# A change to a kernel

A Trainium2 kernel in raw Bass. Each change is traced through the code before it is run; then its result is given, and at the end why.

## The inputs

From the reference program:

~~~python
kernel_name = 'mk_adaln_d1_jaxref_r8_71baa8'
_drawn_inputs = setup_inputs
def setup_inputs(seed: int=0):
    np.random.seed(seed)
    _w = jnp.asarray
    def _L0_attn_setup():
        import jax, jax.numpy as jnp
        import numpy as np
        HIDDEN = 256
        KEY = 256
        EPS = 1e-05
        key = jax.random.key(seed)
        k1, k2, k3 = jax.random.split(key, 3)
        B, S = (4, 256)
        x = jax.random.normal(k1, (B, S, HIDDEN), dtype=jnp.float32)
        bq = 1.0 / np.sqrt(HIDDEN)
        qkv = jax.random.uniform(k2, (HIDDEN, KEY * 3), minval=-bq, maxval=bq, dtype=jnp.float32)
        bo = 1.0 / np.sqrt(KEY)
        o_proj = jax.random.uniform(k3, (KEY, HIDDEN), minval=-bo, maxval=bo, dtype=jnp.float32)
        gamma = jnp.ones((HIDDEN,), dtype=jnp.float32)
        beta = jnp.zeros((HIDDEN,), dtype=jnp.float32)
        return {'x': x, 'qkv': qkv, 'o_proj': o_proj, 'gamma': gamma, 'beta': beta}
    _L0_attn_in = _L0_attn_setup()
    def _L0_ffn_setup():
        import jax, jax.numpy as jnp
        import numpy as np
        TOP_K = 4
        key = jax.random.key(seed)
        ks = jax.random.split(key, 8)
        B, S, D, E, H, HS = (2, 256, 256, 16, 128, 512)
        scaled = lambda k, shape, fan: jax.random.normal(k, shape, jnp.float32) * fan ** (-0.5)
        return {'x': jax.random.normal(ks[0], (B, S, D), jnp.float32), 'w_router': scaled(ks[1], (D, E), D), 'we1': scaled(ks[2], (E, D, H), D), 'we3': scaled(ks[3], (E, D, H), D), 'we2': scaled(ks[4], (E, H, D), H), 'ws1': scaled(ks[5], (D, HS), D), 'ws3': scaled(ks[6], (D, HS), D), 'ws2': scaled(ks[7], (HS, D), HS)}
    _L0_ffn_in = _L0_ffn_setup()
    _L0_c = _w((lambda *s: np.random.randn(*s).astype(np.float32) * 0.05)(2, 256))
    _L0_wmod = _w((lambda *s: np.random.randn(*s).astype(np.float32) * 0.05)(256, 6 * 256) * 256 ** (-0.5))
    _d = {'L0_attn_x': _L0_attn_in['x'], 'L0_attn_qkv': _L0_attn_in['qkv'], 'L0_attn_o_proj': _L0_attn_in['o_proj'], 'L0_attn_gamma': _L0_attn_in['gamma'], 'L0_attn_beta': _L0_attn_in['beta'], 'L0_ffn_w_router': _L0_ffn_in['w_router'], 'L0_ffn_we1': _L0_ffn_in['we1'], 'L0_ffn_we3': _L0_ffn_in['we3'], 'L0_ffn_we2': _L0_ffn_in['we2'], 'L0_ffn_ws1': _L0_ffn_in['ws1'], 'L0_ffn_ws3': _L0_ffn_in['ws3'], 'L0_ffn_ws2': _L0_ffn_in['ws2'], 'L0_c': _L0_c, 'L0_wmod': _L0_wmod}
    _x0 = _d['L0_attn_x']
    _d['L0_attn_x'] = jax.random.normal(jax.random.fold_in(jax.random.key(seed), 1), (2, 1024, 256), dtype=_x0.dtype)
    del _x0
    return _d
def setup_inputs(seed=0):
    import zlib
    import numpy as np
    out = dict(_drawn_inputs(seed))
    spreads = {'L0_attn_gamma': (1.0, 0.6), 'L0_attn_beta': (0.0, 0.8)}
    factors = {'L0_attn_qkv': 5.127,
     'L0_attn_o_proj': 5.288,
     'L0_ffn_w_router': 3.585,
     'L0_ffn_we1': 3.366,
     'L0_ffn_we3': 3.273,
     'L0_ffn_we2': 3.227,
     'L0_ffn_ws1': 7.321,
     'L0_ffn_ws3': 6.899,
     'L0_ffn_ws2': 6.845}
    for name, (base, spread) in spreads.items():
        noise = np.random.default_rng([zlib.crc32(name.encode()), seed]).standard_normal(out[name].shape)
        drawn = base * np.exp(spread * noise) if base else spread * noise
        out[name] = jnp.asarray(drawn.astype(out[name].dtype))
    for name, factor in factors.items():
        out[name] = (out[name] * factor).astype(out[name].dtype)
    return out
~~~

## The kernel

This version passes the check below. Parts that the changes do not touch are left out, as marked.

~~~python
from contextlib import ExitStack
import concourse.bass as bass
from concourse import mybir
F32 = mybir.dt.float32
F32R = mybir.dt.float32r
I32 = mybir.dt.int32
U32 = mybir.dt.uint32
ALU = mybir.AluOpType
ACT = mybir.ActivationFunctionType
AX = mybir.AxisListType
PE_ENGINE, SP_ENGINE = mybir.EngineType.PE, mybir.EngineType.SP
P = 128
D = 256
DC = D // P
B, S = 2, 1024
T = B * S
NT = S // P
# ... lines 18 to 20 left out
H = 128
HS = 512
SH = HS // H
EX = SH + E
TB = 512
NB = T // TB
# ... lines 27 to 41 left out
CAP = T
XG_ROWS = E * CAP + P
NTL = (T * TOPK - E) // P + E + 1
NPAIR = NTL // 2
UNITS_SH = NB * SH
RING = 4
Y_ROWS = T * (1 + TOPK) + 2 * RING * P
LOADS = ((0, 4), (7, 12), (4, 7), (12, 16))
LOAD_OF = {e: n for n, (first, end) in enumerate(LOADS) for e in range(first, end)}
def tiles_of(n):
    return range(1 if n == NPAIR - 1 else 2)
def loads_of(n):
    return sum(len(tiles_of(m)) for m in range(n % RING, n + 1, RING))
def products(n):
    return sum(1 + len(tiles_of(m)) for m in range(n + 1))
HALVES = 2 * NB
ADDED_BY_POOL = HALVES - 2
KEPT = 4
TAIL = 3
def slot_of(t):
    return t if t < KEY_SLOTS else t - KEY_SLOTS
def key_runs(first, end):
    runs = []
    for t in range(first, end):
        if runs and slot_of(t) == runs[-1][1] + runs[-1][2]:
            runs[-1][2] += 1
        else:
            runs.append([t - first, slot_of(t), 1])
    return runs
def units_of(t):
    row, i = divmod(t, NT)
    first = row * UNITS + (i if i < BT else BT + 2 * (i - BT))
    return [(first + n // BT, n, min(BT, i + 1 - n)) for n in range(0, i + 1, BT)]
UNITS = BT + 2 * (NT - BT)
PT_RING = 3
def tile_of_unit(u):
    row, v = divmod(u, UNITS)
    return row * NT + (v if v < BT else BT + (v - BT) // 2)
GROUPS = ((0, 3), (3, 6), (6, 9), (9, 12), (12, 16))
NG = len(GROUPS)
def group_of(t):
    return next(g for g, (first, end) in enumerate(GROUPS) if first <= t < end)
def tiles_in(g):
    return GROUPS[g][1] - GROUPS[g][0]
SENDS = {s: 4 for s in range(8, 17)}
RANKED_AT = (6, 9, 12, 15)
def norms_of(s):
    if s < 0:
        return [[(n, t)] for n, t in ((1, s + 5), (2, s + 4)) if t >= 0]
    later = ((1, s + 4), (2, s + 3)) if s > 0 else ()
    group = [(n, t) for n, t in (*later, (3, s - 2)) if 0 <= t < TILES]
    return [group] if group else []
POWERS = {}
for _group in (g for s in range(FIRST, LAST + 2) for g in norms_of(s)):
    _count = len(set(POWERS.values())) + 1
    for _norm in _group:
        POWERS[_norm] = _count
# ... lines 99 to 105 stand in the diff
    yb = nc.dram_tensor("y_rows", (Y_ROWS, D), F32, kind="Internal").ap()
    ctx = ExitStack()
    with ctx:
        def sem(name):
            return ctx.enter_context(nc.semaphore(name))
        ORIGIN = (nc.sbuf_base + 31) // 32 * 32
        A, Bq, C, X1, HR = 0, 15360, 32768, 40960, 45056
        MISC = 49664
        free = [MISC]
        def at(name, where, shape, dt=F32):
            return nc.alloc_sbuf_tensor_at(name, list(shape), dt, offset=ORIGIN + 4 * where)
        def sb(name, shape, dt=F32):
            n = 1
            for m in shape[1:]:
                n *= m
            where = free[0]
            free[0] += (n + 7) // 8 * 8
            return at(name, where, shape, dt)
        w_raw_s = at("w_raw_shared", A, [P, SH, WX])
        w_lo_s = at("w_lo_shared", A, [P, SH, WX], F32R)
        w_hi_s = at("w_hi_shared", A + 3072, [P, SH, WX], F32R)
        w_raw_r = at("w_raw_routed", A + 6144, [P, E, WX])
        w_lo_r = at("w_lo_routed", A + 6144, [P, E, WX], F32R)
        qkv_sb = at("qkv_sb", A, [P, DC, 3 * D])
        o_sb = at("o_sb", A + 1536, [P, DC, D])
        wmod_sb = at("wmod_sb", A + 2048, [P, DC, 6 * D])
        wT_sb = at("wT_sb", A + 5120, [P, 3, DC, D])
        x_in = at("x_in", A + 6656, [P, 4, D])
        h = at("h", A + 7680, [P, 2, D])
        xn = at("xn", A + 8192, [P, 2, D])
        xf = at("xf", A + 8704, [P, 2, DC, P])
        probs = at("probs", A + 9216, [P, 2, S])
        mod_a = at("mod_a", A + 11264, [P, B, 3 * D])
        SCR = A + 13824
        gate_tmp = at("gate_tmp", SCR, [P, B, D])
        silu_b = at("silu_b", SCR + 512, [P, B, DC, P])
        mask_raw = at("mask_raw", SCR + 1280, [P, P])
        rpool = at("rpool", Bq, [P, 17408], F32R)
        w_hi_r = at("w_hi_routed", Bq + 3072, [P, E, WX], F32R)
        act_g = at("act_g", Bq + 15360, [P, KEPT, TB])
        act_t = at("act_t", HR, [P, KEPT, TB])
        assert KEPT * TB <= RING * 2 * D
        def unit(n):
            first = 2 * (n % 2) if n < AHEAD else (6, 0, 2)[(n - AHEAD) % TAIL]
            return first, (act_g if n < UNITS_SH - KEPT else act_t)[:, n % KEPT, :]
        h2T_hi = at("h2T_hi", C, [P, NB, DC, TB], F32R)
        h2T_lo = at("h2T_lo", C + 4096, [P, NB, DC, TB], F32R)
        xT_hi = at("xT_hi", C, [P, 2, 2, DC, P], F32R)
        gT_hi = at("gT_hi", C + 1024, [P, 2, 2, P], F32R)
        r_silu = at("r_silu", C + 1536, [P, 2, 2, H])
        xT_lo = at("xT_lo", C + 4096, [P, 2, 2, DC, P], F32R)
        gT_lo = at("gT_lo", C + 5120, [P, 2, 2, P], F32R)
        r_g = at("r_g", C + 5632, [P, 2, 2, H])
        x1 = at("x1", X1, [P, TILES, D])
        hrow = at("hrow", HR, [P, TILES, ROW])
        hrow_i = hrow[:].bitcast(I32)
        empty = at("empty", HR + (TILES - 1) * ROW, [P, ROW])
# ... lines 163 to 171 left out
        earlier = sb("earlier", [P, P])
# ... lines 173 to 206 left out
        before = sb("before", [P, E, BT])
# ... lines 208 to 242 left out
        ps = ctx.enter_context(nc.psum_tensor("ps", [P, 8, BANK], F32))
# ... lines 244 to 292 left out
        s_ab, s_y, s_silu, s_g, s_gated, s_shared = (sem(n) for n in (
# ... lines 294 to 297 left out
        s_rxT, s_rxhi, s_rxlo, s_rgu, s_rsilu, s_rg, s_rgT, s_rghi, s_rglo, s_rdown, s_ry = (sem("r_" + n) for n in (
            "xT", "xhi", "xlo", "gate_up", "silu", "g", "gT", "ghi", "glo", "down", "y"))
# ... lines 300 to 316 left out
        def _(sp):
# ... lines 318 to 393 left out
            for j in range(HALVES):
# ... lines 395 to 404 left out
        def _(pool):
# ... lines 406 to 502 left out
            pool.wait_ge(s_shared, UNITS_FIRST // SH)
# ... lines 504 to 508 left out
        def _(act):
# ... lines 510 to 537 left out
            nc.scalar.activation(wqk_hi, ps[:, 6, :].rearrange("p (c d) -> p c d", c=DC), ACT.Copy,
                                 scale=D ** -0.5).then_inc(s_wqk_hi, 1)
# ... lines 540 to 561 left out
            def silu_step(n):
                bank, whole = unit(n)
                act.wait_ge(s_ab, n + 1)
                if n < KEPT:
                    done(act, "vq", TILES - 1)
                elif n < UNITS_SH - KEPT:
                    act.wait_ge(s_y, n - KEPT + 1)
                nc.scalar.activation(whole, ps[:, bank, :], ACT.Silu).then_inc(s_silu, 1)
# ... lines 570 to 573 left out
            def norm2(t):
# ... lines 575 to 578 left out
                nc.scalar.activation(hrow[:, t, 0:D], x1[:, t, :], ACT.Identity, scale=rstd[:, 2, j:j + 1],
                                     bias=shift[:, 2, t % 4:t % 4 + 1]).then_inc(tl["z2"], 1)
            def norm2_cols(t):
# ... lines 582 to 585 left out
                for c in range(DC):
                    last = nc.scalar.activation(h2f[:, t % 2, c, :], ps[:, Y0, c * P:(c + 1) * P], ACT.Identity,
                                                scale=mod_cols[:, t // NT, 1, c:c + 1],
# ... lines 589 to 598 left out
            for s in range(FIRST, LAST + 1):
# ... lines 600 to 618 left out
                if s == LAST:
                    router_exp(NG - 2)
                    load_table(ACT.Silu)
                    silu_step(0)
# ... lines 623 to 625 left out
                    if s - 5 >= 0 and s < LAST:
                        norm2_rows(s - 5)
                    norm2_hi(s - 4)
                t = s + 2
                if 0 <= t < TILES:
                    at = slot_of(t) * P
                    done(act, "xT", t)
                    if t == 0:
                        act.wait_ge(s_ld_cols, 32)
                    done(act, "xlo", t - 2)
                    for c in range(DC):
                        last = nc.scalar.activation(xf[:, t % 2, c, :], ps[:, Y0, c * P:(c + 1) * P], ACT.Identity,
                                                    scale=cols[:, 0, c:c + 1], bias=cols[:, 1, c:c + 1])
                    last.then_inc(tl["xf"], 1)
                    done(act, "xf", t)
                    if t >= KEY_SLOTS:
                        done(act, "scores", NT - 1)
                    nc.scalar.activation(xnT_hi[:, :, at:at + P], xf[:, t % 2, :, :], ACT.Copy
                                         ).then_inc(tl["xhi"], 1)
                t = s
                if 0 <= t < TILES:
                    done(act, "negmax", t)
                    if t >= 2:
                        done(act, "pT", units_of(t - 2)[-1][0])
                    done(act, "rinv", t - 4)
                    nc.scalar.activation(probs[:, t % 2, 0:(t % NT + 1) * P], score_banks(t), ACT.Exp,
                                         bias=negmax[:, t % 4:t % 4 + 1],
                                         accum_out=rowsum[:, t % 4:t % 4 + 1]).then_inc(tl["exp"], 1)
                t = s + 1
                if 0 <= t < TILES:
                    done(act, "vq", t)
                    done(act, "scores", t - 2)
                    if t >= KEY_SLOTS:
                        done(act, "pv", NT - 1)
                    nc.scalar.activation(vq(V_HI, Q_HI, t), ps[:, Y1, :].rearrange("p (two x) -> p two x", two=2),
                                         ACT.Copy).then_inc(tl["vqhi"], 1)
                if s == -2:
                    wvo_split(0)
                    gate_a_copy()
                    load_table(ACT.Exp)
                t = s + 3
                if 0 <= t < TILES:
                    done(act, "shift2", t)
                    done(act, "xT", t - 2)
                    nc.scalar.activation(xn[:, t % 2, :], h[:, t % 2, :], ACT.Identity,
                                         scale=rstd[:, 1, place_of(2, t):place_of(2, t) + 1], bias=shift[:, 1, t % 4:t % 4 + 1]
                                         ).then_inc(tl["xn"], 1)
                if s - 1 in RANKED_AT and s < LAST:
                    router_exp(RANKED_AT.index(s - 1))
                if 12 <= s < 12 + SH:
                    split_shared(s - 12)
            norm2(TILES - 2)
            norm2_cols(TILES - 3)
            norm2_rows(TILES - 4)
            silu_step(1)
            norm2(TILES - 1)
            norm2_cols(TILES - 2)
            norm2_rows(TILES - 3)
# ... lines 684 to 690 stand in the diff
                    norm2_rows(TILES - 2)
                    norm2_hi(TILES - 1)
                if n == 3:
                    norm2_rows(TILES - 1)
                if n == 2:
                    router_exp(NG - 1)
                    load_table(ACT.Silu)
                for e in splits.get(n, []):
                    split_routed(e)
            def x_hi(n):
                act.wait_ge(s_rxT, n + 1)
                if n >= 2:
                    act.wait_ge(s_rgu, n - 2 + 1)
                nc.scalar.activation(xT_hi[:, n % 2].rearrange("p i c t -> p (i c t)"), ps[:, 6 + n % 2, :], ACT.Copy
                                     ).then_inc(s_rxhi, 1)
            def g_rows_hi(n):
                act.wait_ge(s_rgT, n + 1)
                if n >= 2:
                    act.wait_ge(s_rdown, n - 2 + 1)
                nc.scalar.activation(gT_hi[:, n % 2].rearrange("p i t -> p (i t)"), ps[:, 2 + n % 2, 0:2 * P],
                                     ACT.Copy).then_inc(s_rghi, 1)
            def silu_rows(n):
                act.wait_ge(s_rgu, n + 1)
                if n >= 2:
                    act.wait_ge(s_rg, products(n - 2))
                nc.scalar.activation(r_silu[:, n % 2], ps[:, n % 2, :].rearrange("p (i w) -> p i w", i=2)[:, :, 0:H],
                                     ACT.Silu).then_inc(s_rsilu, 1)
            def y_rows(n):
                r = n % RING
                act.wait_ge(s_rdown, n + 1)
                if n >= RING:
                    act.wait_ge(s_back[r], 16 * loads_of(n - RING))
# ... lines 723 to 728 stand in the diff
                if n == 0:
                    x_hi(1)
                if n + 2 < NPAIR:
                    x_hi(n + 2)
                if 0 <= n - 1 < NPAIR:
                    g_rows_hi(n - 1)
                if SPLIT_FIRST + n < E:
                    split_routed(SPLIT_FIRST + n)
                if 0 <= n - 2:
                    y_rows(n - 2)
            for n in range(AHEAD, UNITS_SH):
                silu_step(n)
        @block.vector
        def _(dve):
            nc.vector.memset(silu_b[:], 1.0).then_inc(s_ones, 1)
            dve.wait_ge(s_ones, 1)
            dve.wait_ge(s_siluc, 1)
            for b in range(B):
                for c in range(DC):
                    nc.vector.tensor_scalar(silu_b[:, b, c, :], silu_b[:, b, c, :], silu_c[:, b, c:c + 1], None,
                                            ALU.mult).then_inc(s_silub, 1)
            dve.wait_ge(s_wt_mm, 2)
            nc.vector.tensor_copy(wT_sb[:, 1, :, :], ps[:, 7, :].rearrange("p (k c) -> p k c", k=DC)
                                  ).then_inc(s_wt_d, 1)
            def modulation1(b):
                dve.wait_ge(s_mod1_mm, b + 1)
                nc.vector.tensor_copy(mod_a[:, b, 0:D], ps[:, b, 0:D]).then_inc(s_mod1, 1)
                nc.vector.tensor_scalar(mod_a[:, b, D:2 * D], ps[:, b, D:2 * D], 1.0, None, ALU.add
                                        ).then_inc(s_mod1, 1)
            gates = [0]
            def gate(dst, src, tmp):
                def then(ins):
                    gates[0] += 1
                    ins.then_inc(s_gt, 1)
                then(nc.vector.tensor_scalar(tmp, src, 0.0, 2.0, ALU.is_ge, ALU.mult))
                if src is not dst:
                    then(nc.vector.tensor_copy(dst, src))
                dve.wait_ge(s_gt, gates[0])
                then(nc.vector.scalar_tensor_tensor(out=dst, in0=dst, scalar=-1.0, in1=dst, op0=ALU.mult,
                                                    op1=ALU.max))
                dve.wait_ge(s_gt, gates[0])
                then(nc.vector.tensor_scalar(dst, dst, GATE_FLOOR, None, ALU.max))
                dve.wait_ge(s_gt, gates[0])
                return nc.vector.scalar_tensor_tensor(out=dst, in0=tmp, scalar=-1.0, in1=dst, op0=ALU.add,
                                                      op1=ALU.mult)
            def gate_a(b):
                dst = mod_a[:, b, 2 * D:3 * D]
                if b == 0:
                    dve.wait_ge(s_ga_mm, 1)
                    gate(dst, ps[:, 2, 0:D], gate_tmp[:, b, :]).then_inc(s_ga, 1)
                else:
                    dve.wait_ge(s_ga_raw, 1)
                    dve.wait_ge(s_ga, 1)
                    gate(dst, dst, gate_tmp[:, b, :]).then_inc(s_ga, 1)
            def wqk_split():
                dve.wait_ge(s_wqk_hi, 1)
                nc.vector.scalar_tensor_tensor(out=wqk_lo, in0=ps[:, 6, :].rearrange("p (c d) -> p c d", c=DC),
                                               scalar=D ** -0.5, in1=wqk_hi.bitcast(F32), op0=ALU.mult,
# ... lines 787 to 1016 left out
            def g_step(n):
                bank, whole = unit(n)
                dve.wait_ge(s_silu, n + 1)
                nc.vector.scalar_tensor_tensor(out=whole, in0=whole, scalar=1.0 / (TOPK + 1), in1=ps[:, bank + 1, :],
                                               op0=ALU.mult, op1=ALU.mult).then_inc(s_g, 1)
            def shared_out(b):
                dve.wait_ge(s_y, SH * (b + 1))
# ... lines 1024 to 1038 left out
            def add_shared(j):
                y, _ = part(j)
                dve.wait_ge(s_y, SH * (j // 2 + 1))
# ... lines 1042 to 1051 left out
            def add_last(j):
                y, _ = part(j)
                dve.wait_ge(s_yin[TOPK - 1][j // 4], 16)
                summed()
                then(nc.vector.tensor_tensor(y[:, 0], y[:, 0], y[:, TOPK - 1], ALU.add))
            def scale(j):
                y, _ = part(j)
                if j >= HALVES // 2:
                    dve.wait_ge(s_added, j - HALVES // 2 + 1)
                else:
                    summed()
                b = j // 2
                nc.vector.tensor_tensor(y[:, 0], y[:, 0],
                                        gate_b[:, b * TB // S:b * TB // S + 1, :].broadcast_to((P, BT // 2, D)),
                                        ALU.mult).then_inc(s_scaled, 1)
# ... lines 1067 to 1070 left out
            for s in range(FIRST, LAST + 1):
# ... lines 1072 to 1094 left out
                if s == LAST:
                    g_step(0)
# ... lines 1097 to 1126 left out
                if 0 <= t < TILES:
                    done(dve, "exp", t)
                    done(dve, "x1", t - 4)
                    nc.vector.reciprocal(rinv[:, t % 4:t % 4 + 1], rowsum[:, t % 4:t % 4 + 1]
                                         ).then_inc(tl["rinv"], 1)
                if 0 <= s + 1 < TILES and s != -1:
                    vq_lo(s + 1)
                if 0 <= c < TILES:
                    done(dve, "h", c)
                    stats(2, h[:, c % 2, :], c)
                t = s - 1
                if 0 <= t < TILES:
                    if t in RANKED_AT:
                        rank_read(RANKED_AT.index(t))
                    if t >= 3:
                        logits(t - 3)
                    done(dve, "rinv", t)
                    done(dve, "resid", t)
                    done(dve, "pv", t)
                    nc.vector.scalar_tensor_tensor(out=x1[:, t, :], in0=pv_out(t),
                                                   scalar=rinv[:, t % 4:t % 4 + 1], in1=x1[:, t, :],
                                                   op0=ALU.mult, op1=ALU.add).then_inc(tl["x1"], 1)
                if 0 <= c < TILES:
                    stats_end(2, c, "shift2")
                if 0 <= t < TILES:
                    done(dve, "x1", t)
                    stats(3, x1[:, t, :], t)
                if 0 <= s - 4:
                    norm2_lo(s - 4)
                if 0 <= t < TILES:
                    stats_end(3, t, "shift3")
                if s == 0:
                    modulation1(1)
                if s == 3:
                    gate_a(1)
                if s == 4:
                    wvo_gate(1)
                if s == 11:
                    gate_b_chain()
                if s in RANKED_AT:
                    route_choose(RANKED_AT.index(s))
                if s in RANKED_AT:
                    route_count(RANKED_AT.index(s))
                if s - 1 in RANKED_AT:
                    route_slots(RANKED_AT.index(s - 1))
                if 12 <= s < 12 + SH:
                    split_shared(s - 12)
            g_step(1)
            logits(TILES - 3)
            norm2_lo(TILES - 3)
            logits(TILES - 2)
            norm2_lo(TILES - 2)
            g_step(2)
            logits(TILES - 1)
            route_choose(NG - 1)
            route_count(NG - 1)
            g_step(3)
            rank_read(NG - 1)
# ... lines 1185 to 1191 stand in the diff
                if n == 5:
                    route_places()
                if n == 6:
                    route_tables()
                    route_marks()
                for e in splits.get(n, []):
                    split_routed(e)
            def x_lo_rows(n):
                dve.wait_ge(s_rxhi, n + 1)
                nc.vector.tensor_tensor(xT_lo[:, n % 2].rearrange("p i c t -> p (i c t)"), ps[:, 6 + n % 2, :],
                                        xT_hi[:, n % 2].rearrange("p i c t -> p (i c t)").bitcast(F32), ALU.subtract
                                        ).then_inc(s_rxlo, 1)
            def g_rows_lo(n):
                dve.wait_ge(s_rghi, n + 1)
                nc.vector.tensor_tensor(gT_lo[:, n % 2].rearrange("p i t -> p (i t)"), ps[:, 2 + n % 2, 0:2 * P],
                                        gT_hi[:, n % 2].rearrange("p i t -> p (i t)").bitcast(F32), ALU.subtract
                                        ).then_inc(s_rglo, 1)
            def g_rows(n):
                dve.wait_ge(s_rsilu, n + 1)
                dve.wait_ge(s_ends[n % RING], 16 * loads_of(n))
                if n >= 2:
                    dve.wait_ge(s_rgT, n - 2 + 1)
                of = slice(2 * n, 2 * n + len(tiles_of(n)))
                nc.vector.tensor_tensor(dest[:, of], ends[:, n % RING, 0:len(tiles_of(n)), 0].bitcast(I32),
                                        aside[:, 0, of], ALU.max).then_inc(s_rg, 1)
                for i in tiles_of(n):
                    nc.vector.scalar_tensor_tensor(out=r_g[:, n % 2, i, :], in0=r_silu[:, n % 2, i, :],
                                                   scalar=ends[:, n % RING, i, 1:2],
                                                   in1=ps[:, n % 2, i * D + H:(i + 1) * D], op0=ALU.mult,
# ... lines 1221 to 1226 stand in the diff
                if n == 0:
                    x_lo_rows(1)
                if n + 2 < NPAIR:
                    x_lo_rows(n + 2)
                if 0 <= n - 1:
                    g_rows_lo(n - 1)
                if SPLIT_FIRST + n < E:
                    split_routed(SPLIT_FIRST + n)
            add_place(1, 0)
            g_step(AHEAD)
            add_place(1, 1)
            g_step(AHEAD + 1)
# ... lines 1239 to 1249 stand in the diff
                add_shared(j)
                scale(j)
            for j in range(HALVES - 2, HALVES):
                add_shared(j)
            for j in range(HALVES - 2, HALVES):
                scale(j)
                finish(j)
        @block.tensor
        def _(pe):
            def split3(dst, w, x_, first, last):
                nc.tensor.matmul(dst, w[0], x_[0], start=first, stop=False)
                nc.tensor.matmul(dst, w[0], x_[1], start=False, stop=False)
                return nc.tensor.matmul(dst, w[1], x_[0], start=False, stop=last)
            def modulation(dst, n0, n1, b):
                for c in range(DC):
                    last = nc.tensor.matmul(dst, silu_b[:, b, c, :], wmod_sb[:, c, n0:n1], start=(c == 0),
                                            stop=(c == DC - 1))
                return last
            pe.wait_ge(s_silub, 2)
            pe.wait_ge(s_ld_wmod[0], 16)
            modulation(ps[:, 0, :], 0, 2 * D, 0).then_inc(s_mod1_mm, 1)
            pe.wait_ge(s_const, 5)
            pe.wait_ge(s_ld_qkv, 16)
            for m, bank in ((0, 6), (1, 7), (2, 5)):
                for k in range(DC):
                    for c in range(DC):
                        last = nc.tensor.transpose(ps[:, bank, k * D + c * P:k * D + (c + 1) * P],
                                                   qkv_sb[:, c, m * D + k * P:m * D + (k + 1) * P], ident[:])
                last.then_inc(s_wt_mm, 1)
            pe.wait_ge(s_wt_a, 1)
            pe.wait_ge(s_wt_d, 1)
            for c in range(DC):
                for k in range(DC):
                    last = nc.tensor.matmul(ps[:, 6, c * D:(c + 1) * D], wT_sb[:, 0, k, c * P:(c + 1) * P],
                                            wT_sb[:, 1, k, :], start=(k == 0), stop=(k == DC - 1))
            last.then_inc(s_wqk_mm, 1)
            pe.wait_ge(s_ld_wmod[1], 16)
            modulation(ps[:, 2, 0:D], 2 * D, 3 * D, 0).then_inc(s_ga_mm, 1)
            pe.wait_ge(s_wt_a, 2)
            pe.wait_ge(s_ld_o, 16)
            for c in range(DC):
                for k in range(DC):
                    last = nc.tensor.matmul(ps[:, 7, c * D:(c + 1) * D], wT_sb[:, 2, k, c * P:(c + 1) * P],
                                            o_sb[:, k, :], start=(k == 0), stop=(k == DC - 1))
            last.then_inc(s_wvo_mm, 1)
            def modulation1():
                pe.wait_ge(s_silub, 4)
                modulation(ps[:, 1, :], 0, 2 * D, 1).then_inc(s_mod1_mm, 1)
            def gate_a():
                modulation(ps[:, 3, 0:D], 2 * D, 3 * D, 1).then_inc(s_ga_mm, 1)
            def modulation2():
                pe.wait_ge(s_ld_wmod[2], 16)
                for half in range(2):
                    for m in range(DC):
                        n0 = (3 + half) * D + m * P
                        for c in range(DC):
                            last = nc.tensor.matmul(ps[:, 4, (half * DC + m) * B:(half * DC + m + 1) * B],
# ... lines 1307 to 1349 left out
            def gate_up(n, parts=(0, 1)):
                b, e = divmod(n, SH)
                pe.wait_ge(s_wlo_s, min(e, n) + 1)
                if n == 1:
                    done(pe, "exp", TILES - 1)
                elif 2 <= n < AHEAD:
                    pe.wait_ge(s_g, n - 2 + 1)
                elif n >= AHEAD + TAIL:
                    pe.wait_ge(s_g, n - TAIL + 1)
                for part_ in parts:
                    bank, to = unit(n)[0] + part_, (w1_at, w3_at)[part_]
                    if n == 0 and to is w3_at:
                        done(pe, "x1", TILES - 2)
                    for c in range(DC):
                        cols_ = slice(to(c), to(c) + H)
                        last = split3(ps[:, bank, :], (w_hi_s[:, e, cols_], w_lo_s[:, e, cols_]),
                                      (h2T_hi[:, b, c, :], h2T_lo[:, b, c, :]), c == 0, c == DC - 1)
                if 1 in parts:
                    last.then_inc(s_ab, 1)
            def down(n):
                b, e = divmod(n, SH)
                pe.wait_ge(s_g, n + 1)
                if e == 0 and 0 < b < NB - 1:
                    pe.wait_ge(s_shared, b)
                if n == UNITS_FIRST:
                    pe.wait_ge(s_ry, NPAIR)
                if e == 0 and b == NB - 1:
                    pe.wait_ge(s_g, max(m for m in range(UNITS_SH) if unit(m)[0] == LAST_ROWS) + 1)
                for j in range(BT):
                    to = ps[:, (LAST_ROWS if b == NB - 1 else 4) + j // 2, j % 2 * D:(j % 2 + 1) * D]
                    tok = slice(j * P, (j + 1) * P)
                    last = nc.tensor.matmul(to, unit(n)[1][:, tok], w_raw_s[:, e, W2:WX],
                                            start=(e == 0 and j % 2 == 0), stop=(e == SH - 1), skip_group_check=True)
                last.then_inc(s_y, 1)
            for s in range(FIRST, LAST + 1):
# ... lines 1385 to 1438 left out
                    if t == 0:
                        pe.wait_ge(s_wqk_lo, 1)
                    for c in range(DC):
                        last = nc.tensor.transpose(ps[:, Y0, c * P:(c + 1) * P], xn[:, t % 2, c * P:(c + 1) * P],
                                                   ident[:])
                    last.then_inc(tl["xT"], 1)
                t = s + 1
                if 0 <= t < TILES:
                    done(pe, "xlo", t)
                    done(pe, "vqlo", t - 1)
                    if t % NT == 0:
                        pe.wait_ge(s_wvo_lo, t // NT + 1)
                    tok = slice(slot_of(t) * P, (slot_of(t) + 1) * P)
                    for c in range(DC):
                        split3(ps[:, Y1, 0:D], (xnT_hi[:, c, tok], xnT_lo[:, c, tok]),
                               (wvo_hi[:, t // NT, c, :], wvo_lo[:, t // NT, c, :]), c == 0, c == DC - 1)
                    for m in range(DC):
                        for c in range(DC):
                            last = split3(ps[:, Y1, D + m * P:D + (m + 1) * P],
                                          (wqk_hi[:, c, m * P:(m + 1) * P], wqk_lo[:, c, m * P:(m + 1) * P]),
                                          (xnT_hi[:, c, tok], xnT_lo[:, c, tok]), c == 0, c == DC - 1)
                    last.then_inc(tl["vq"], 1)
                if s == LAST:
                    gate_up(1)
                    transpose_back(s - 3)
                t = s - 1
                if 0 <= t < TILES:
                    done(pe, "x1", t - 2)
                    if t == 0:
                        pe.wait_ge(s_mod1, 4)
                    if t == 1:
                        pe.wait_ge(s_ga_raw, 1)
                    if t >= 3:
                        logits(t - 3, pv_side(t, LG_AT, E))
                    row0, i = t // NT * NT, t % NT
                    for u, first, n in units_of(t):
                        done(pe, "ptlo", u)
                        for j in range(n):
                            slot = slot_of(row0 + first + j)
                            last = split3(pv_out(t),
                                          [m[:, u % PT_RING, j * P:(j + 1) * P] for m in (pT_hi, pT_lo)],
                                          [m[:, slot, :] for m in (v_hi, v_lo)],
                                          first + j == 0, first + j == i)
                    if t in RANKED_AT:
                        g = RANKED_AT.index(t)
                        last = rank(g, pv_side(t, RANK_AT, tiles_in(g) * E))
                    last.then_inc(tl["pv"], 1)
                if 0 <= s - 3 and s < LAST:
                    transpose_back(s - 3)
                if s == LAST - 1:
                    done(pe, "exp", TILES - 2)
                    gate_up(0)
            def last_logits(t):
                done(pe, "x1", TILES - 1)
                done(pe, "lg", t - 1)
                logits(t, ps[:, Y1, LG_AT + (t - (TILES - 4)) * E:LG_AT + (t - (TILES - 4) + 1) * E]
                       ).then_inc(s_lg_mm, 1)
# ... lines 1496 to 1502 stand in the diff
                    transpose_back(TILES - 1)
                    down(1)
                    last_logits(TILES - 1)
                if n == 3:
                    transpose_back(TILES)
                if n == 4:
                    done(pe, "lg", TILES - 1)
                    tile_places()
                    rank(NG - 1, ps[:, Y1, RANK_AT:RANK_AT + tiles_in(NG - 1) * E]).then_inc(s_rank_mm, 1)
                if n == 7:
                    done(pe, "h2row", TILES - 1)
                    tile_values()
                if 4 <= n < UNITS_FIRST + 2:
                    down(n - 2)
            HELD = 24
            expert = [nc.alloc_register(PE_ENGINE, f"expert{n}") for n in range(2 * HELD)]
            def load_experts(first, end, to):
                pe.load(expert[2 * to:2 * (to + end - first)], places[0:1, 2 * NTL + 2 * first:2 * NTL + 2 * end])
            def experts_of(n):
                return [pe.snap(expert[2 * (n % HELD) + i], min_val=0, max_val=E - 1) for i in range(2)]
            def row(w, e, first, end):
                return w[:, bass.ds(e, 1), first:end].rearrange("p a w -> p (a w)")
            def rows_back(n):
                pe.wait_ge(s_xs[n % RING], 16 * loads_of(n))
                if n >= 2:
                    pe.wait_ge(s_rxlo, n - 2 + 1)
                else:
                    pe.wait_ge(s_places, 3)
                for i in tiles_of(n):
                    for c in range(DC):
                        last = nc.tensor.transpose(ps[:, 6 + n % 2, (i * DC + c) * P:(i * DC + c + 1) * P],
                                                   xs[:, n % RING, i, c * P:(c + 1) * P], ident[:])
                last.then_inc(s_rxT, 1)
            def rows_gate_up(n, of):
                pe.wait_ge(s_rxlo, n + 1)
# ... lines 1538 to 1544 stand in the diff
                elif SPLIT_FIRST < 2 * n + 2 <= E:
                    pe.wait_ge(s_wlo_r, 2 * n + 2)
                for i in tiles_of(n):
                    for c in range(DC):
                        last = split3(ps[:, n % 2, i * D:(i + 1) * D],
                                      (xT_hi[:, n % 2, i, c, :], xT_lo[:, n % 2, i, c, :]),
                                      (row(w_hi_r, of[i], c * D, (c + 1) * D), row(w_lo_r, of[i], c * D, (c + 1) * D)),
                                      c == 0, c == DC - 1)
                last.then_inc(s_rgu, 1)
            def g_back(n):
                pe.wait_ge(s_rg, products(n))
                if n >= 2:
                    pe.wait_ge(s_rglo, n - 2 + 1)
                else:
                    pe.wait_ge(s_g, AHEAD)
                for i in tiles_of(n):
                    last = nc.tensor.transpose(ps[:, 2 + n % 2, i * P:(i + 1) * P], r_g[:, n % 2, i, :], ident[:])
                last.then_inc(s_rgT, 1)
            def rows_down(n, of):
                pe.wait_ge(s_rglo, n + 1)
                if n >= 2:
                    pe.wait_ge(s_ry, n - 2 + 1)
                else:
                    pe.wait_ge(s_shared, UNITS_FIRST // SH)
                for i in tiles_of(n):
                    last = split3(ps[:, 4 + n % 2, i * D:(i + 1) * D], (gT_hi[:, n % 2, i, :], gT_lo[:, n % 2, i, :]),
                                  (row(w_hi_r, of[i], W2, WX), row(w_lo_r, of[i], W2, WX)), True, True)
                last.then_inc(s_rdown, 1)
# ... lines 1573 to 1579 stand in the diff
                if done_pairs > 0 and done_pairs % 8 == 0 and HELD + done_pairs <= NPAIR:
                    load_experts(HELD + done_pairs - 8, HELD + done_pairs, done_pairs - 8)
                if n < NPAIR:
                    of[n] = experts_of(n)
                    rows_gate_up(n, of[n])
                if n == 0:
                    rows_back(1)
                if n + 2 < NPAIR:
                    rows_back(n + 2)
                if n == NPAIR:
                    gate_up(AHEAD, (0,))
                if n == NPAIR + 1:
                    gate_up(AHEAD, (1,))
                if 0 <= n - 1 < NPAIR:
                    g_back(n - 1)
                if 0 <= n - 2:
# ... lines 1596 to 1604 stand in the diff
_OUTS = [((B, S, D), 'float32')]
def kernel(**inputs):
    import numpy as _np
    import concourse.bacc as _bacc
    from concourse import mybir as _mybir
    from concourse.bass_utils import run_bass_kernel_spmd as _run
    nc = _bacc.Bacc("TRN2", target_bir_lowering=False, num_devices=1)
    arrays, args = {}, []
    for name in _INS:
        a = _np.ascontiguousarray(inputs[name])
        arrays[f"in_{name}_dram"] = a
        args.append(nc.dram_tensor(f"in_{name}_dram", a.shape, _mybir.dt.from_np(a.dtype), kind="ExternalInput").ap())
    for i, (shape, dtype) in enumerate(_OUTS):
        dt = _mybir.dt.from_np(_np.dtype(dtype))
        args.append(nc.dram_tensor(f"out_{i}_dram", shape, dt, kind="ExternalOutput").ap())
    adaln_block(nc, *args)
    r = _run(nc, [arrays], core_ids=[0])
    return r.results[0]["out_0_dram"]
~~~

## The check

Each version is built for the chip and then run in the instruction-level simulator with its race detector on. The run must end, and the outputs must be finite and agree with the reference within bounds. A version can fail by a data race, a semaphore race, a deadlock, NaN or inf, wrong values, a read of memory that it has not written, or a refusal by the build. The simulator fills memory that was never written with NaN and refuses most reads of bytes that still belong to an earlier tile. The race detector takes semaphore waits and drains, with what follows from them, as order. Queue order serves between TensorE's matmuls and transposes, except in the row-tile case below; on another engine it does not order a compute instruction's write after an earlier compute instruction's read, whatever the distance. It also counts as data races, when nothing orders them, two engines on one PSUM bank and 32-partition quadrant, reads included; two matmuls from different row tiles of one tiling mode into one bank and quadrant; and two Pool instructions in which different Q7 cores both read or both write the same 16 partitions, the cores being counted from each operand's start partition. A wait on an engine's compute instruction covers its earlier compute instructions. Most reads of SBUF or PSUM bytes last written under another tensor's name are refused, padding included.

## Change 1, to the kernel above

~~~diff
--- before.py
+++ after.py
@@ -99,7 +99,7 @@
 def place_of(n, t):
     return (t + n - 1) % 4
 UNITS_FIRST = 8
-AHEAD = 11
+AHEAD = 12
 SPLIT_FIRST = 10
 def adaln_block(nc, x, qkv, o_proj, gamma, beta, w_router, we1, we3, we2, ws1, ws3, ws2, c_in, wmod, out):
     xg = nc.dram_tensor("xg_rows", (XG_ROWS, ROW), F32, kind="Internal").ap()
@@ -684,7 +684,7 @@
             norm2_hi(TILES - 3)
             norm2_hi(TILES - 2)
             splits = {3: [0, 1], 4: [2, 3], 5: [4, 5], 6: [6], 7: [7], 8: [8], 9: [9]}
-            for n in range(2, AHEAD):
+            for n in range(2, AHEAD - 1):
                 silu_step(n)
                 if n == 2:
                     norm2_cols(TILES - 1)
@@ -723,6 +723,7 @@
                 nc.scalar.activation(y_sb[:, r].rearrange("p i d -> p (i d)"), ps[:, 4 + n % 2, :], ACT.Copy
                                      ).then_inc(s_ry, 1)
             x_hi(0)
+            silu_step(AHEAD - 1)
             for n in range(NPAIR + 2):
                 if n < NPAIR:
                     silu_rows(n)
@@ -1185,7 +1186,7 @@
             route_slots(NG - 1)
             norm2_lo(TILES - 1)
             splits = {4: [0, 1], 5: [2, 3], 6: [4, 5], 7: [6, 7], 8: [8], 9: [9]}
-            for n in range(SH, AHEAD):
+            for n in range(SH, AHEAD - 1):
                 g_step(n)
                 if n == SH + 1:
                     shared_out(0)
@@ -1221,6 +1222,7 @@
                                                    op1=ALU.mult).then_inc(s_rg, 1)
             x_lo_rows(0)
             shared_out(UNITS_FIRST // SH - 1)
+            g_step(AHEAD - 1)
             for n in range(NPAIR + 1):
                 if n < NPAIR:
                     g_rows(n)
@@ -1239,11 +1241,11 @@
             add_place(2, 0)
             add_place(2, 1)
             g_step(AHEAD + 2)
-            for n, halves in ((AHEAD + 3, (0, 1)), (AHEAD + 4, (2, 3))):
-                for j in halves:
-                    add_last(j)
-                    scale(j)
-                g_step(n)
+            for j in range(HALVES // 2):
+                if j == 2:
+                    g_step(AHEAD + 3)
+                add_last(j)
+                scale(j)
             for j in range(HALVES // 2, HALVES):
                 add_last(j)
             for j in range(HALVES // 2, HALVES - 2):
@@ -1496,7 +1498,7 @@
             transpose_back(TILES - 2)
             down(0)
             last_logits(TILES - 3)
-            for n in range(2, AHEAD):
+            for n in range(2, AHEAD - 1):
                 gate_up(n)
                 if n == 2:
                     last_logits(TILES - 2)
@@ -1538,7 +1540,7 @@
                 if n >= 2:
                     pe.wait_ge(s_rg, products(n - 2))
                 else:
-                    pe.wait_ge(s_g, AHEAD)
+                    pe.wait_ge(s_g, max(m for m in range(AHEAD) if unit(m)[0] == 0) + 1)
                 if n == 0:
                     pe.wait_ge(s_whi_r, SPLIT_FIRST)
                     pe.wait_ge(s_wlo_r, SPLIT_FIRST)
@@ -1573,7 +1575,9 @@
             pe.wait_ge(s_places, 3)
             for first in range(0, HELD, 8):
                 load_experts(first, first + 8, first)
+            gate_up(AHEAD - 1, (0,))
             rows_back(0)
+            gate_up(AHEAD - 1, (1,))
             of = {}
             for n in range(NPAIR + 2):
                 done_pairs = n - 2
@@ -1596,9 +1600,9 @@
                     rows_down(n - 2, of[n - 2])
             for n in range(AHEAD + 1, UNITS_SH):
                 gate_up(n)
-                if n - 4 >= UNITS_FIRST:
-                    down(n - 4)
-            for n in range(UNITS_SH - 4, UNITS_SH):
+                if n - 5 >= UNITS_FIRST:
+                    down(n - 5)
+            for n in range(UNITS_SH - 5, UNITS_SH):
                 down(n)
 _INS = ['L0_attn_x', 'L0_attn_qkv', 'L0_attn_o_proj', 'L0_attn_gamma', 'L0_attn_beta', 'L0_ffn_w_router',
         'L0_ffn_we1', 'L0_ffn_we3', 'L0_ffn_we2', 'L0_ffn_ws1', 'L0_ffn_ws3', 'L0_ffn_ws2', 'L0_c', 'L0_wmod']
~~~

### Trace

1. The diff, hunk by hunk.
- `AHEAD = 12`: alters `unit(n)`, `gate_up`'s branches, and every use of the name.
- ACT loop `range(2, AHEAD - 1)`: still 2..10. `silu_step(AHEAD - 1)` (unit 11) is added after `x_hi(0)`.
- DVE loop `range(SH, AHEAD - 1)`: still 4..10. `g_step(11)` is added after `shared_out(1)`.
- DVE tail: `g_step(AHEAD + 3)` moves to `j == 2`; the `AHEAD + 4` step goes.
- PE loop `range(2, AHEAD - 1)`: still 2..10.
- `rows_gate_up`: for n < 2 the wait becomes the last unit in bank 0, plus one.
- PE: `gate_up(11, (0,))` and `gate_up(11, (1,))` go around `rows_back(0)`.
- PE tail: `down` lags by 5, and the last five downs follow.

2. Bank map. `UNITS_SH` is 4 * 4 = 16. By `2 * (n % 2) if n < AHEAD`, unit 10 has banks 0/1 and unit 11 now has 2/3 (formerly 6/7). From 12, `(6, 0, 2)[(n - AHEAD) % TAIL]` gives 12: 6/7, 13: 0/1, 14: 2/3, 15: 6/7. The activation buffer depends on `UNITS_SH - KEPT` = 12, not on `AHEAD`: unit 11 stays in `act_g[:, 3, :]` and 12..15 take the four slots of `act_t`.

3. Does early `gate_up(11)` overwrite unread PSUM? It takes `elif 2 <= n < AHEAD` and waits `s_g` >= 10, so `g_step(9)` has finished on bank 3, and that step waited for unit 9's silu, which read bank 2. Both calls carry the wait. Only the second part increments `s_ab`, to 12. Since `silu_step(11)` waits `s_ab` >= 12, no reader enters bank 2 or 3 while PE still writes the unit.

4. Are its SBUF operands intact? Unit 11 is b = 2, e = 3. It reads `h2T_hi` at C+2048..C+3071 and `h2T_lo` at C+6144..C+7167. The routed buffers `xT_hi`, `gT_hi`, `r_silu` end at C+2048, and `r_g` ends at C+6144. No overlap. Unit 8 in the earlier loop already read the same b = 2 columns, and `s_wlo_s` >= 4 covers weight e = 3.

5. Is `act_g[:, 3, :]` free? `silu_step(11)` has 4 <= 11 < 12, so it waits `s_y` >= 8: `down(7)`, the reader of unit 7 in slot 3, is complete. `down(7)` is issued at loop trip n = 9 (`4 <= n < UNITS_FIRST + 2`), inside the unchanged range 2..10. The next user of index 3 is unit 15, in `act_t`.

6. Weakened wait in `rows_gate_up`: does it still protect banks 0 and 1? `max(m for m in range(AHEAD) if unit(m)[0] == 0) + 1` gives m = 10, so `s_g` >= 11. `g_step(10)` read bank 1 and followed the silu that read bank 0. Trip 0 writes bank 0 and trip 1 writes bank 1. Unit 11 is in 2/3, so requiring 12 is unnecessary here. `g_back(0)` and `g_back(1)`, which write banks 2 and 3, keep `pe.wait_ge(s_g, AHEAD)` = 12, which covers `g_step(11)`. That closes the place where the two uses of 2/3 meet.

7. Do the insertions form a cycle? PE: part 0 (needs `s_g` 10), `rows_back(0)`, part 1, `rows_gate_up(0)` (needs `s_rxlo` 1). ACT: `x_hi(0)` needs `s_rxT` 1, from `rows_back(0)`; then `silu_step(11)` needs `s_ab` 12, issued before `rows_gate_up(0)`; then `silu_rows(0)`. DVE: `x_lo_rows(0)` needs `s_rxhi` 1, `shared_out(1)` needs `s_y` 8, `g_step(11)` needs `s_silu` 12, then `g_rows(0)` needs `s_rsilu` 1. Each wait points to work already issued ahead of the waiter's dependants. `g_back(0)` at trip 1 needs `s_g` 12 and `s_rg`; neither needs later PE work. `rows_down(0)` needs `s_shared` 2, given before `g_step(11)`. No cycle.

8. Tail PSUM reuse. `NPAIR` is 80 // 2 = 40. At trip 40 `gate_up(12)` writes bank 6 and at 41 bank 7, with no `s_g` wait. PE waited `s_rxlo` >= 40 in `rows_gate_up(39)`, so the DVE reads of 6/7 are done, and the ACT reads before them. `gate_up(13)` takes 0/1: `g_back(39)` waited `s_rg` >= `products(39)`, which closes `silu_rows` and `g_rows`. `gate_up(14)` takes 2/3: `rows_down(39)` waited `s_rglo` >= 40. `gate_up(15)` returns to 6/7: 15 >= `AHEAD + TAIL` gives `s_g` >= 13, unit 12. Each reuse has its wait.

9. Is every unit taken once? `gate_up`: 0..10, 11, 12, then 13..15. `silu_step`: 0..10, 11, 12..15. `g_step`: 0..3, 4..10, 11, then 12, 13, 14, and 15 at j = 2. `down`: 0..7; 8, 9, 10 at n = 13, 14, 15; then 11..15. Dropping `AHEAD + 4` is right, since it would be 16.

10. Does the longer lag of `down` break anything? `down(8)` waits `s_ry` >= 40 and `s_shared` >= 2 before writing banks 4/5. ACT's `y_rows(39)` stands at its trip 41, ahead of `silu_step(12)`, so `s_ry` is not held back. `down(8..11)` read four distinct `act_g` slots, none rewritten by units 12..15. `add_shared(4)` waits `s_y` >= 12, from `down(11)`, which needs only `s_g` 12.

11. `down(12)` writes from `LAST_ROWS`, whose value is left out. The wait is computed from the same map: 0 gives `s_g` 14, 2 gives 15, 6 gives 16. All `gate_up` calls are issued before it in each case. `g_step(15)` depends on `gate_up(15)` and on adds 0 and 1, which in the old order also stood before `g_step(14)`. None of units 12..15 waits for `s_y` in `silu_step`. So every one of the three values is safe and free of a cycle.

12. Does `act_t` get overwritten or written too early? Of its alias neighbours, `hrow` is printed and another stands in omitted lines. Its first writer is still unit 12, after the routed ACT loop and with `s_ab` >= 13, issued behind all `rows_back` calls. The printed guard for that first write is as strong as before.

13. Does the DVE tail keep its sums in order? `add_last(j)` then `scale(j)` for j = 0..3 have the same sequence; `scale` calls `summed()` for j < 4. `g_step` increments only `s_g`, and its data are `act_t` and PSUM, so moving it changes no count used by the sums.

14. Operand legality: the moved instructions keep their shapes; banks 2 and 3 already served odd units, and one product fills 512 fp32 columns of one bank, which the Trainium skill gives as the limit. Its warning that colliding engines raise an error is met by steps 3, 6 and 8.

15. No fault remains in the printed lines. The riskiest new access is unit 11's use of banks 2/3 beside the start of the routed pairs, closed by `pe.wait_ge(s_g, AHEAD)` in `g_back`; the relaxed bank 0/1 wait is closed at 11. Omitted lines that use `AHEAD` are the residual risk. The forecast is a pass.

Verdict before the run: it passes the check (chance of passing: 90 in 100).

### Result

The version passed the check. It also gave the right result on a Trainium2 chip.

## Why change 1 passed

A near version failed with a data race:

~~~text
PsumBankConflict: PSUM bank conflict (core 0): Activation READ(ps) and the earlier PE WRITE(ps) both use PSUM bank 4, partitions 0-31, and nothing orders them: the earlier instruction is PE instruction #2106 and engine Activation is only synchronized with PE instructions through #2083.
Prior Instruction I-10062 :  PE Matmult out=[dt.float32@ps_set+2304:[[4096, 128], [1, 256]]] in=[dt.float32@w_raw_shared_49_set+1280:[[3072, 128], [1, 256]], dt.float32@act_g_69_set+640:[[2048, 128], [1, 128]]] start_tensor_calc=False stop_tensor_calc=False tile_size=(128, 128) tile_position=(0, 0) 
[cut]
~~~

From that version to this one:

~~~diff
--- before.py
+++ after.py
@@ -1601,7 +1601,7 @@
             for n in range(AHEAD + 1, UNITS_SH):
                 gate_up(n)
-                if n - 4 >= UNITS_FIRST:
-                    down(n - 4)
-            for n in range(UNITS_SH - 4, UNITS_SH):
+                if n - 5 >= UNITS_FIRST:
+                    down(n - 5)
+            for n in range(UNITS_SH - 5, UNITS_SH):
                 down(n)
 _INS = ['L0_attn_x', 'L0_attn_qkv', 'L0_attn_o_proj', 'L0_attn_gamma', 'L0_attn_beta', 'L0_ffn_w_router',
~~~

The easiest place to break was the start of the tail's `down` calls. The routed loop takes unit 12, so `range(AHEAD + 1, UNITS_SH)` starts at 13. With `AHEAD` 12 and a lag of 5, the first trip calls `down(8)`, trips 14 and 15 call `down(9)` and `down(10)`, and the last loop calls 11 to 15: each unit once.

`down(8)` is not only a product. It alone meets `if n == UNITS_FIRST: pe.wait_ge(s_ry, NPAIR)`, which holds PE until ACT's `y_rows` copies have left banks 4 and 5. It also opens that block's accumulation, by `start=(e == 0 and j % 2 == 0)`.

The near version kept the lag of 4: its trips gave `down(9)`, `down(10)`, `down(11)`, then 12 to 15. `down(8)` was never issued, and the wait went with it. The message's writer fits `down(9)`, j = 1: weight offset 1280 is e = 1, `act_g` offset 640 is slot 1, `ps` offset 2304 is bank 4. The ACT reader is likely `y_rows(38)`, which reads bank 4. The checker's stated rule, two engines on one bank and quadrant with nothing ordering them, decides it; the Trainium skill's PSUM page reports the same collision as a hardware error. The near version is not run on a chip.

The trace in hindsight. The forecast was right. Step 9's count, "8, 9, 10 at n = 13, 14, 15; then 11..15", and step 10's "`down(8)` waits `s_ry` >= 40" decided it; the trace did not say that the old lag would lose unit 8.

Step 10 is false where `down(11)` "needs only `s_g` 12": that is its own wait, but it is queued behind `gate_up(15)`, which waits `s_g` >= 13. `g_step(12)` comes before `add_shared(4)`, so no cycle follows.

Step 12's "as strong as before" does not hold for the `s_ab` wait taken alone, though ACT's place behind `y_rows(39)`, which waits `s_rdown` >= 40, makes up for it. The wait is still `s_ab` >= 13, but `gate_up(12)` used to run in the tail, behind `rows_down(39)`, and its second part now comes ahead of `rows_down(39)` at trip 41. All `rows_back` calls still precede it.

Steps 11 and 12 rested on left-out lines: the value of `LAST_ROWS` and the alias of `act_t` that is not printed. The pass settles both for this checker, and the chip run gave the right result.

To carry over. When a change moves a unit out of a software-pipelined loop whose start depends on a constant, list which units the lagged consumer still takes, and check that the one carrying the wait for the previous phase and the accumulation's start flag is among them.
